# A change to a kernel

A Trainium2 kernel in raw Bass. Each change is traced through the code before it is run; then its result is given, and at the end why.

## The inputs

From the reference program:

~~~python
kernel_name = 'mk_vit_tower_cls_d1_tok_img768_r4_0d3323'
~~~

The reference program's inputs, by name, type and shape:

~~~text
x: float32 [16, 128, 128, 3]
cls_tok: float32 [1, 1, 192]
L0_tok_W: float32 [768, 192]
L0_tok_b: float32 [192]
L0_attn_w_qkv: float32 [192, 768]
L0_attn_temp: float32 [12, 1]
L0_attn_w_out: float32 [768, 192]
L0_attn_b_out: float32 [192]
L0_ffn_ln1_g: float32 [192]
L0_ffn_ln1_b: float32 [192]
L0_ffn_W1: float32 [768, 192]
L0_ffn_b1: float32 [768]
L0_ffn_ln2_g: float32 [768]
L0_ffn_ln2_b: float32 [768]
L0_ffn_W2: float32 [192, 768]
L0_ffn_b2: float32 [192]
L0_ffn_sparsity: float32 []
~~~

## The kernel

This version passes the check below. Parts that the changes do not touch are left out, as marked.

~~~python
from contextlib import ExitStack
import numpy as np
import concourse.bass as bass
from concourse import mybir
from concourse.alu_op_type import AluOpType as ALU
ACT = mybir.ActivationFunctionType
AX = mybir.AxisListType
F32 = mybir.dt.float32
BF16 = mybir.dt.bfloat16
I32 = mybir.dt.int32
F16 = mybir.dt.float16
U16 = mybir.dt.uint16
P = 128
BATCH = 16
PATCHES = 64
SEQ = PATCHES + 1
D = 192
HALF = D // 2
HID = 768
C = HID // P
HEADS = 12
IPT = P // PATCHES
TILES = BATCH // IPT
EPS = 1e-5
N_W = HID * D
WCOLS = N_W // P
HI_ROUNDS = 15
LO_ROUNDS = 16
ROUNDS = HI_ROUNDS + LO_ROUNDS
FOLD = SEQ // 2
BIG = 3.0e38
LIFT = 2.0 ** 127
ROUND_MAGIC = 1.5 * 2.0 ** 23
MCH = WCOLS // P
ONES_CH = 2
# ... lines 36 to 42 stand in the diff
def head_row(h):
    c = h // 2
    return 32 * (c % 4) + 2 * (c // 4) + h % 2
def vit_block(nc, x_t, cls_tok, tok_w, rows3, w_qkv, temp_cols, w_out, ln1_gb, w1_flat, w1_t, b1,
              ln2_gb, w2_t, sparsity, head_cols, rows_ident, out):
    ctx = ExitStack()
    with ctx:
# ... lines 50 to 53 left out
        def sem(name):
            return ctx.enter_context(nc.semaphore(name))
# ... lines 56 to 59 left out
        wqkv_sb = sb("wqkv_sb", [HALF, 2, HID])
        wout_sb = sb("wout_sb", [P, C, D])
        temp_sb = sb("temp_sb", [P, C, 32])
        ln1gb_sb = sb("ln1gb_sb", [HALF, 2, 2])
# ... lines 64 to 77 left out
        hT_all = sb("hT_all", [HALF, 2, TILES * P + 1])
# ... lines 79 to 107 left out
        yT = sb("yT", [HALF + 1, 2, 2, P + BATCH])
        w1q = sb("w1q", [HALF + 1, 2, HID])
        w1t_sb = sb("w1t_sb", [HALF, 2, HID])
        w1neg = sb("w1neg", [HALF, 2, HID])
        gb1_s = sb("gb1_s", [HALF, 2, 2])
        gb2_s = sb("gb2_s", [P, 2, C])
# ... lines 114 to 117 left out
        bet_b = sb("bet_b", [P, C, P])
# ... lines 119 to 130 left out
        absw = sb("absw", [P, 2, WCOLS])
        hi16 = sb("hi16", [P, 2, WCOLS], U16)
        lo16 = sb("lo16", [P, 2, WCOLS], U16)
        wide = sb("wide", [P, 2, WCOLS])
        cmask = sb("cmask", [P, 2, WCOLS], BF16)
# ... lines 136 to 147 left out
        sel = sb("sel", [P, 12, 2])
# ... lines 149 to 156 left out
        cnt_all = ps_c[:, 4:6]
# ... lines 158 to 166 left out
        ffn_in = sem("ffn_in")
# ... lines 168 to 209 left out
        yn_turned = sem("yn_turned")
        yT_ready = sem("yT_ready")
        crow_in_h1 = sem("crow_in_h1")
        hid_done = sem("hid_done")
# ... lines 214 to 226 left out
        part_copied = sem("part_copied")
        count_done = sem("count_done")
        base_ready = sem("base_ready")
# ... lines 230 to 236 stand in the diff
        tern_step = sem("tern_step")
        scale_ready = sem("scale_ready")
        gb_ready = sem("gb_ready")
        w2g_ready = sem("w2g_ready")
        bet_ready = sem("bet_ready")
# ... lines 242 to 244 left out
        N_FFN = 4
        CLS = TILES
        JOBS = [(t, 0, P) for t in range(TILES)]
        JOBS.insert(CLS_WITH + 1, (CLS, P, BATCH))
        NJ = len(JOBS)
        starts = [EARLY + TILES + sum(map(len, ATTN_PLAN[:i])) for i in range(len(ATTN_PLAN))]
        rounds_of = {i: {place: starts[i] + k for k, place in enumerate(places)}
                     for i, places in enumerate(ATTN_PLAN)}
        block = ctx.enter_context(nc.Block())
        def job(i):
            t, col, n = JOBS[i]
            return t, CLS_WITH if t == CLS else t, col, n, h1c[:] if t == CLS else h1[:, t, :]
        def last_job(t):
            return t + 2 if t >= CLS_WITH else t + 1
        def width(t):
            return P + BATCH if t == CLS_WITH else P
        def stores_before(i, j):
            return sum(1 if t == CLS else IPT for t, _, _ in JOBS[i:j:2])
        @block.sync
        def _(sp):
# ... lines 265 to 274 left out
            sp.dma_start(w1t_sb[:], w1_t).then_inc(ffn_in, 16)
            sp.dma_start(w1q[HALF:HALF + 1, 1, :], b1).then_inc(ffn_in, 16)
            sp.dma_start(ln1gb_sb[:], ln1_gb).then_inc(ffn_in, 16)
            sp.dma_start(ln2gb_sb[:], ln2_gb).then_inc(ffn_in, 16)
# ... lines 279 to 292 left out
        def ffn_turn_bank(j):
            return ps_c if j % 2 == 0 else ps_l
# ... lines 295 to 301 left out
        def _(pe):
# ... lines 303 to 319 left out
            def embed(t, ks):
                if ks[0] == 0:
                    if t == 0:
                        pe.wait_ge(tokw_in, 16)
                    if t >= 3:
                        pe.wait_ge(h0_ready, t - 2)
                    pe.wait_ge(x_in[t], 16)
                dst = embed_bank(t)[:, 0:D]
                for k in ks:
                    last = nc.tensor.matmul(dst, x_sb[:, t, k, :], tokw_sb[:, k, :],
                                            start=(k == 0), stop=(k == C - 1))
                if ks[-1] == C - 1:
                    last.then_inc(tok_done, 1)
# ... lines 333 to 341 left out
            def project(t, cs):
                if cs[0] == 0:
                    pe.wait_ge(hT_ready, t + 2)
                    if t == 0:
                        pe.wait_ge(wqkv_in, 16)
                    else:
                        pe.wait_ge(w_copied, t)
                n = P + 1 if t == 0 else P
                at = t * P + (t > 0)
                for c in cs:
                    for k in range(2):
                        last = nc.tensor.matmul(ps_w[:, c // 3, (c % 3) * n:(c % 3 + 1) * n],
                                                wqkv_sb[:, k, c * P:(c + 1) * P], hT_all[:, k, at:at + n],
                                                start=(k == 0), stop=(k == 1))
                if cs[-1] == C - 1:
                    last.then_inc(w_done, 1)
# ... lines 358 to 371 left out
            def spread(t, cs):
                if cs[0] == 0:
                    pe.wait_ge(pi_ready, t + 1)
                    if t == 0:
                        pe.wait_ge(h0_ready, TILES)
                        pe.wait_ge(hT_ready, TILES + 1)
                    else:
                        pe.wait_ge(inv_sum_ready, t)
                for c in cs:
                    last = nc.tensor.matmul(ps_b[:, c // 3, (c % 3) * 2 * (SEQ + 1):(c % 3 + 1) * 2 * (SEQ + 1)],
                                            hrows_sb[:, c, :], pi[:, :, :].rearrange("h b n -> h (b n)"),
                                            start=True, stop=True)
                if cs[-1] == C - 1:
                    last.then_inc(spread_done, 1)
            def combine(t, cs):
                if cs[0] == 0:
                    pe.wait_ge(oT_ready, t + 1)
                    if t == 0:
                        pe.wait_ge(attn_in, 16 * N_ATTN)
                    if t >= 1:
                        pe.wait_ge(h1_ready, t)
                for c in cs:
                    last = nc.tensor.matmul(ps_o[:, 0:D], oT[:, t % 2, c, :], wout_sb[:, c, :],
                                            start=(c == 0), stop=(c == C - 1))
                if cs[-1] == C - 1:
                    last.then_inc(out_done, 1)
# ... lines 398 to 404 left out
            def beta_row():
                pe.wait_ge(tern_step, 4)
                pe.wait_ge(bet_ready, 1)
# ... lines 408 to 415 left out
            def turn_yn(t):
                pe.wait_ge(yn_ready, t + 1)
                if t == 0:
                    pe.wait_ge(gb_ready, 2)
                if t == 1:
                    pe.wait_ge(exp_done, 2 * TILES)
                if t >= 2:
                    pe.wait_ge(yT_ready, 2 * (t - 1))
                if t == CLS_WITH:
                    pe.wait_ge(ync_ready, 1)
                bank = ffn_turn_bank(t)
                for k in range(2):
                    at = 128 + k * width(t)
                    last = nc.tensor.transpose(bank[0:HALF, at:at + P], yn[:, t % 2, k * HALF:(k + 1) * HALF], ident)
                    if t == CLS_WITH:
                        last = nc.tensor.transpose(bank[0:HALF, at + P:at + P + BATCH],
                                                   ync[:, k * HALF:(k + 1) * HALF], ident[0:BATCH, 0:BATCH])
                last.then_inc(yn_turned, 1)
            def hidden(t):
                n = width(t)
                pe.wait_ge(yT_ready, 2 * (t + 1))
                if t == 0:
                    pe.wait_ge(tern_step, 2)
# ... lines 439 to 443 left out
                for c in range(C):
                    for k in range(2):
                        last = nc.tensor.matmul(hidden_bank(t)[:, c // 3, (c % 3) * n:(c % 3 + 1) * n],
                                                w1q[0:HALF + k, k, c * P:(c + 1) * P], yT[0:HALF + k, t % 2, k, 0:n],
                                                start=(k == 0), stop=(k == 1))
                last.then_inc(hid_done, 1)
            def contract(i):
                _, ht, at, n, _ = job(i)
# ... lines 452 to 459 left out
                for c in range(C):
                    nc.tensor.matmul(dst[0:n, 0:D + 1], gl[:, ht % 2, c, at:at + n], w2g[:, c, :],
                                     start=(c == 0), stop=(c == C - 1))
                pe.wait_ge(gsum_ready, ht + 1)
                nc.tensor.matmul(dst[0:n, D + 1:D + 2], gsum[:, ht % 2, at:at + n], ones[:, 0:1],
                                 start=True, stop=True).then_inc(ffn_done, 1)
            pe.wait_ge(ones_set, 4)
            embed(0, range(C))
            for r in range(EARLY):
                count(r)
                embed(1, range(3 * r, 3 * r + 3))
                total(r)
# ... lines 472 to 490 stand in the diff
            for s in range(TILES):
                rr = rounds_of.get(s, {})
                ahead = s + 1 < TILES
# ... lines 494 to 499 left out
                if 1 <= s < TILES - 1:
                    project(s + 1, range(1, 2))
                if 0 in rr:
                    total(rr[0])
                if ahead:
                    project(s + 1, range(2 if s > 0 else 4, 5))
                if 1 in rr:
                    count(rr[1])
                if ahead:
# ... lines 509 to 535 stand in the diff
                if s + 2 < TILES:
                    project(s + 2, range(0, 1))
            turn_yn(0)
            hidden(0)
            combine(TILES - 2, range(C))
# ... lines 541 to 544 left out
            combine(TILES - 1, range(C))
# ... lines 546 to 558 left out
        def _(act):
# ... lines 560 to 565 left out
            def signs_of(r):
# ... lines 567 to 570 left out
                with nc.allow_low_precision(reason="whole numbers up to WCOLS are exact in float16"):
                    nc.scalar.activation(signs[:], keys[:, 1, ONES_COLS:], ACT.Sign, bias=cand[:, 1:2], scale=-1.0,
                                         accum_out=part[:, 1:2])
            def copy_part(r):
                act.wait_ge(part_done, r + 1)
                nc.scalar.copy(part[:, 0:4:3], cnt_part).then_inc(part_copied, 1)
            def copy_hT(f):
                act.wait_ge(hn_turned, f + 1)
                src = turn_bank(f)[0:HALF, 0:2 * P].rearrange("p (k n) -> p k n", k=2)
                if f == 0:
                    nc.scalar.copy(hT_all[:, :, P:P + 1], src[:, :, 0:1]).then_inc(hT_ready, 1)
                else:
                    at = (f - 1) * P + (f > 1)
                    nc.scalar.copy(hT_all[:, :, at:at + P], src).then_inc(hT_ready, 1)
# ... lines 585 to 594 left out
            def square_w(t):
# ... lines 596 to 598 left out
                for src, at in w_parts(t):
                    last = nc.scalar.activation(at(wsq), src, ACT.Square)
                last.then_inc(wsq_ready, 1)
            def copy_w(t):
                if t >= 2:
                    act.wait_ge(wwp_ready, t - 1)
                for src, at in w_parts(t):
                    last = nc.scalar.copy(at(w_s), src)
                last.then_inc(w_copied, 1)
            def exps(t):
                act.wait_ge(nmx_ready, t + 1)
                for b in range(IPT):
                    nc.scalar.activation(ex[:, b, :], ps_l[:, b * SEQ:(b + 1) * SEQ], ACT.Exp, bias=nmx[:, b:b + 1],
                                         accum_out=sm[:, b:b + 1]).then_inc(exp_done, 1)
            def scale_pi(t):
                act.wait_ge(rsm_ready, t + 1)
                if t >= 1:
                    act.wait_ge(spread_done, t)
# ... lines 617 to 622 stand in the diff
                if t >= 2:
                    act.wait_ge(ffn_done, last_job(t - 2))
                src = hidden_bank(t)[:, :, 0:3 * n].rearrange("p k (c n) -> p k c n", n=n)
                dst = gl[:, t % 2, :, 0:n].rearrange("p (k c) n -> p k c n", k=2)
# ... lines 627 to 631 left out
            def gamma_w2():
                act.wait_ge(gb_ready, 2)
                act.wait_ge(tern_step, 4)
                for c in range(C):
                    nc.scalar.activation(w2g[:, c, 0:D], w2q[:, c, :], ACT.Copy, scale=gb2_s[:, 0, c:c + 1])\
                        .then_inc(w2g_ready, 1)
            for r in range(EARLY):
                signs_of(r)
                copy_part(r)
            for t in range(TILES):
                r = EARLY + t
# ... lines 643 to 654 stand in the diff
                    nc.scalar.activation(hi_value[:, m, :], hi16[:, m, :], ACT.Copy, scale=65536.0)\
                        .then_inc(hi_value_ready, 1)
                if t in (1, 2):
                    m = t - 1
                    nc.scalar.activation(absw[:, m, :], flat[m], ACT.Abs, accum_out=asum[:, m:m + 1])\
                        .then_inc(abs_done, 1)
            for s in range(TILES):
                rr = rounds_of.get(s, {})
                ahead = s + 1 < TILES
# ... lines 664 to 674 left out
                if ahead:
                    square_w(s + 1)
                if s == LAST_ROUNDS:
                    copy_part(ROUNDS)
                if 2 in rr:
                    signs_of(rr[2])
                    copy_part(rr[2])
                if ahead:
                    copy_w(s + 1)
# ... lines 684 to 692 stand in the diff
            def rstd_front(f):
                i = f % 2
                n = BATCH if f == 0 else P
# ... lines 696 to 698 left out
                nc.gpsimd.tensor_scalar(rs0[0:n, i, 0:1], mv0[0:n, i, 1:2], EPS, None, ALU.add).then_inc(rs0_step, 1)
# ... lines 700 to 702 left out
            def add_bias(f):
                pool.wait_ge(hn_ready, f + 1)
                if f == 0:
                    nc.gpsimd.tensor_tensor(h0c[:], h0c[:], bout_sb[0:BATCH, :], ALU.add).then_inc(bias_in_h0, 1)
                else:
                    nc.gpsimd.tensor_tensor(h0[:, f - 1, :], h0[:, f - 1, :], bout_sb, ALU.add)\
                        .then_inc(bias_in_h0, 1)
            def spread_cls():
                pool.wait_ge(wcls_copied, 1)
                for i in range(2):
                    for b in range(IPT):
# ... lines 714 to 716 left out
                        nc.gpsimd.tensor_tensor(
                            wsq[:, i, :, :, PATCHES].rearrange("p k (c b) -> p k c b", b=IPT)[:, :, :, b],
                            wcls[:], wcls[:], ALU.mult).then_inc(wcls_spread, 1)
            def dots(t):
# ... lines 721 to 723 left out
                nc.gpsimd.tensor_tensor(wwp[:], w_s[:, t % 2], wp[:, t % 2], ALU.mult).then_inc(wwp_ready, 1)
                pool.wait_ge(wwp_ready, t + 1)
                nc.gpsimd.tensor_tensor(wwp[:, :, :, 0:FOLD], wwp[:, :, :, 0:FOLD], wwp[:, :, :, SEQ - FOLD:SEQ],
                                        ALU.add).then_inc(wwp_folded, 1)
            def plus_one(t):
                pool.wait_ge(ds_ready, t + 1)
                pool.wait_ge(inv_sum_ready, t + 1)
                nc.gpsimd.tensor_tensor(att[:, 0, :], ds[:], inv_sum[:], ALU.mult).then_inc(att_step, 1)
                pool.wait_ge(att_step, 2 * t + 1)
                nc.gpsimd.tensor_scalar(att[:, 1, :], att[:, 0, :], -1.0, -1.0, ALU.mult, ALU.add)\
                    .then_inc(att_step, 1)
            def attend(t):
                pool.wait_ge(att_ready, t + 1)
                if t >= 2:
                    pool.wait_ge(out_done, t - 1)
                src = wp[:, t % 2].rearrange("p k j n -> p (k j) n")
                dst = oT[:, t % 2, :, :].rearrange("p c (b n) -> p (c b) n", b=IPT)
                nc.gpsimd.tensor_tensor(dst, src[:, :, 0:PATCHES],
                                        att[:, 2, :].unsqueeze(2).to_broadcast([P, 12, PATCHES]), ALU.mult)\
                    .then_inc(oT_ready, 1)
                nc.gpsimd.tensor_tensor(ocls[:, :, IPT * t:IPT * (t + 1)],
                                        src[:, :, PATCHES].rearrange("p (c b) -> p c b", b=IPT),
                                        att[:, 2, :].rearrange("p (c b) -> p c b", b=IPT), ALU.mult)\
                    .then_inc(ocls_ready, 1)
            def rstd_mid(t):
                n = BATCH if t == CLS else P
                pool.wait_ge(st1_step, 2 * t + 2)
                nc.gpsimd.tensor_scalar(rs1[0:n, t, 0:1], mv1[0:n, t, 1:2], 1.0 + EPS, EPS * EPS, ALU.mult, ALU.add)\
# ... lines 752 to 755 left out
            def moments(i):
# ... lines 757 to 761 left out
                nc.gpsimd.tensor_tensor(ms[0:n, b, 0:1], mom[0:n, b, 0:1], mom[0:n, b, 0:1], ALU.mult)\
                    .then_inc(ms_step, 1)
                pool.wait_ge(ms_step, 5 * i + 1)
                nc.gpsimd.tensor_tensor(ms[0:n, b, 1:2], mom[0:n, b, 1:2], ms[0:n, b, 0:1], ALU.subtract)\
                    .then_inc(ms_step, 1)
                pool.wait_ge(ms_step, 5 * i + 2)
                nc.gpsimd.tensor_scalar(ms[0:n, b, 0:1], ms[0:n, b, 1:2], 0.0, EPS, ALU.max, ALU.add)\
# ... lines 769 to 773 left out
                nc.gpsimd.tensor_tensor(ms[0:n, b, 3:4], mom[0:n, b, 0:1], ms[0:n, b, 2:3], ALU.mult)\
                    .then_inc(ms_step, 1)
            def add_crow(i):
# ... lines 777 to 782 left out
                nc.gpsimd.tensor_tensor(h, h, crow[0:n, :], ALU.add).then_inc(crow_in_h1, 1)
# ... lines 784 to 786 left out
            pool.wait_ge(row_in, 32)
            rstd_front(0)
            add_bias(0)
# ... lines 790 to 807 stand in the diff
            for i in range(NJ):
                add_crow(i)
                moments(i)
        @block.vector
        def _(dve):
# ... lines 813 to 819 left out
            nc.vector.memset(yT[HALF:HALF + 1, :, 1, :], 1.0).then_inc(memsets, 1)
# ... lines 821 to 828 left out
            def q_op(ins):
                steps[0] += 1
                ins.then_inc(q_step, 1)
                dve.wait_ge(q_step, steps[0])
            def col(i):
                return qs[:, i:i + 1]
            q_op(nc.vector.tensor_scalar(col(0), q_sb[:], float(N_W - 1), None, ALU.mult))
            q_op(nc.vector.tensor_scalar(col(1), col(0), ROUND_MAGIC, None, ALU.add))
            q_op(nc.vector.tensor_scalar(col(1), col(1), ROUND_MAGIC, None, ALU.subtract))
            q_op(nc.vector.tensor_tensor(col(2), col(1), col(0), ALU.is_gt))
            q_op(nc.vector.tensor_tensor(col(2), col(1), col(2), ALU.subtract))
            q_op(nc.vector.tensor_scalar(col(4), col(2), 0.0, float(N_W - 1), ALU.max, ALU.min))
            q_op(nc.vector.tensor_scalar(col(8), col(4), 2.0, None, ALU.mult))
            q_op(nc.vector.tensor_tensor(col(3), col(0), col(2), ALU.subtract))
            q_op(nc.vector.tensor_scalar(col(6), col(3), -1.0, 1.0, ALU.mult, ALU.add))
            q_op(nc.vector.tensor_scalar(col(7), col(3), 0.0, None, ALU.is_gt))
            q_op(nc.vector.tensor_tensor(col(7), col(2), col(7), ALU.add))
            q_op(nc.vector.tensor_scalar(col(5), col(7), 0.0, float(N_W - 1), ALU.max, ALU.min))
# ... lines 847 to 851 left out
            def step(r):
                return 2.0 ** ((HI_ROUNDS if r < HI_ROUNDS else ROUNDS) - 1 - r)
            def masks(r):
# ... lines 855 to 859 left out
                nc.vector.tensor_scalar(cmask[:, 1, 0:ONES_COLS], keys[:, 1, 0:ONES_COLS], cand[:, 1:2], None,
                                        ALU.is_lt).then_inc(mask_ready, 1)
                set_base(r)
            def set_base(r):
                nc.vector.tensor_scalar(base[:, r % 2, :], cand[:], step(r) / 2, None, ALU.subtract).then_inc(base_ready, 1)
# ... lines 865 to 868 left out
            def next_cand(r):
                dve.wait_ge(rise_ready, r + 1)
                dve.wait_ge(base_ready, r + 1)
                nc.vector.tensor_tensor(cand[:], base[:, r % 2, :], rise[:], ALU.add).then_inc(cand_ready, 1)
            def next_masks(r):
# ... lines 874 to 877 left out
                elif r + 1 < ROUNDS:
# ... lines 879 to 881 left out
                    nc.vector.tensor_scalar(cmask[:, 1, 0:ONES_COLS], keys[:, 1, 0:ONES_COLS], rise[:, 1:2],
                                            base[:, r % 2, 1:2], ALU.subtract, ALU.is_lt).then_inc(mask_ready, 1)
                    dve.wait_ge(cand_ready, cands(r + 1))
                    set_base(r + 1)
            def low_keys():
                nc.vector.tensor_tensor(hi_f[:], cand[:], cand_off[:], ALU.subtract).then_inc(low_step, 1)
                dve.wait_ge(low_step, 1)
                nc.vector.tensor_scalar(hi_top[:], hi_f[:], 65536.0, None, ALU.mult).then_inc(low_step, 1)
                dve.wait_ge(low_step, 2)
                dve.wait_ge(hi_value_ready, 2)
                for m in range(2):
                    v = flat[m].bitcast(U16).rearrange("p (n e) -> p n e", e=2)
                    nc.vector.scalar_tensor_tensor(wide[:, m, :], hi_value[:, m, :], hi_top[:, m:m + 1], v[:, :, 0],
                                                   ALU.subtract, ALU.add).then_inc(low_step, 1)
# ... lines 896 to 910 left out
            def take_tok(t):
                dve.wait_ge(tok_done, t + 1)
                src = embed_bank(t)[:, 0:D]
                nc.vector.tensor_tensor(h0[:, t, :], src, tokb_sb, ALU.add).then_inc(h0_ready, 1)
            def norm_front(f):
# ... lines 916 to 921 left out
                nc.vector.tensor_scalar(hn[0:n, i, :], src, mv0[0:n, i, 0:1], rs0[0:n, i, 1:2],
                                        ALU.subtract, ALU.mult).then_inc(hn_ready, 1)
            def temp_cols_in():
                dve.wait_ge(attn_in, 16 * N_ATTN)
                nc.vector.tensor_tensor(tcols[:], hcols_sb[:], temp_sb[:], ALU.mult).then_inc(tcols_ready, 1)
            def norms(t):
                dve.wait_ge(wsq_ready, t + 1)
                if t == 0:
                    dve.wait_ge(wcls_spread, 4 * IPT)
                nc.vector.tensor_reduce(n2[:], wsq[:, t % 2].rearrange("p k j n -> p (k j) n"), AX.X, ALU.add)\
                    .then_inc(norm_step, 1)
            def guard_norms(t):
                dve.wait_ge(norm_step, 3 * t + 1)
                nc.vector.tensor_scalar(inv[:, 0, :], n2[:], 1e-24, None, ALU.max).then_inc(norm_step, 1)
            def invert_norms(t):
                dve.wait_ge(norm_step, 3 * t + 2)
                nc.vector.reciprocal(inv[:, 1, :], inv[:, 0, :]).then_inc(norm_step, 1)
            def place_norms(t):
                dve.wait_ge(norm_step, 3 * t + 3)
                if t == 0:
                    dve.wait_ge(tcols_ready, 1)
                if t >= 1:
                    dve.wait_ge(logits_done, t)
                nc.vector.tensor_tensor(invm[:, :, :].rearrange("p (c b) h -> p c b h", b=IPT),
                                        tcols[:, :, :].unsqueeze(2).to_broadcast([P, C, IPT, 32]),
                                        inv[:, 1, :].rearrange("p (c b) -> p c b", b=IPT).unsqueeze(3)
                                        .to_broadcast([P, C, IPT, 32]), ALU.mult).then_inc(invm_ready, 1)
            def row_max(t):
                dve.wait_ge(logits_done, t + 1)
                nc.vector.tensor_reduce(nmx[:], ps_l[:, 0:IPT * SEQ].rearrange("p (b n) -> p b n", n=SEQ),
                                        AX.X, ALU.max, negate=True).then_inc(nmx_ready, 1)
            def soft_scale(t):
                dve.wait_ge(exp_done, 2 * (t + 1))
                nc.vector.reciprocal(rsm[:], sm[:]).then_inc(rsm_ready, 1)
            def sum_guard(t):
                dve.wait_ge(pi_scaled, 2 * (t + 1))
                nc.vector.tensor_scalar(sp[:, 1, :], sp[:, 0, :], 1e-8, None, ALU.add).then_inc(sp_ready, 1)
            def invert_sum(t):
                dve.wait_ge(sp_ready, t + 1)
                nc.vector.reciprocal(pi[:, :, SEQ], sp[:, 1, :]).then_inc(pi_ready, 1)
            def spread_view():
                return ps_b[:, :, 0:6 * (SEQ + 1)].rearrange("p k (j n) -> p k j n", n=SEQ + 1)
            def weigh(t):
                dve.wait_ge(spread_done, t + 1)
                dve.wait_ge(w_copied, t + 1)
                if t >= 2:
                    dve.wait_ge(ocls_ready, t - 1)
                nc.vector.tensor_tensor(wp[:, t % 2], w_s[:, t % 2], spread_view()[:, :, :, 0:SEQ], ALU.mult)\
                    .then_inc(wp_ready, 1)
                if t >= 1:
                    dve.wait_ge(att_step, 2 * t)
                nc.vector.tensor_copy(inv_sum[:].rearrange("p (k j) -> p k j", k=2), spread_view()[:, :, :, SEQ])\
                    .then_inc(inv_sum_ready, 1)
            def sum_dots(t):
                dve.wait_ge(wwp_folded, t + 1)
                if t >= 1:
                    dve.wait_ge(att_step, 2 * t)
                nc.vector.tensor_reduce(ds[:], wwp[:, :, :, 0:SEQ - FOLD].rearrange("p k j n -> p (k j) n"),
                                        AX.X, ALU.add).then_inc(ds_ready, 1)
            def invert_att(t):
                dve.wait_ge(att_step, 2 * t + 2)
                if t >= 1:
                    dve.wait_ge(ocls_ready, t)
                nc.vector.reciprocal(att[:, 2, :], att[:, 1, :]).then_inc(att_ready, 1)
            def take_out(t):
                n = P if t < TILES else BATCH
                src = h0[:, t, :] if t < TILES else h0c[:]
                dve.wait_ge(out_done, t + 1)
                dve.wait_ge(bias_in_h0, min(t + 2, TILES + 1))
                nc.vector.tensor_tensor(h1[:, t, :] if t < TILES else h1c[:], ps_o[0:n, 0:D], src, ALU.add)\
                    .then_inc(h1_ready, 1)
            def stats_mid(t):
                n = P if t < TILES else BATCH
                dve.wait_ge(h1_ready, t + 1)
                nc.vector.bn_stats(st1[0:n, t % 2, :], h1[:, t, :] if t < TILES else h1c[:]).then_inc(st1_step, 1)
            def aggr_mid(t):
                n = P if t < TILES else BATCH
                dve.wait_ge(st1_step, 2 * t + 1)
                nc.vector.bn_aggr(mv1[0:n, t, :], st1[0:n, t % 2, :]).then_inc(st1_step, 1)
            done = [0]
# ... lines 1002 to 1009 stand in the diff
                sel_op(nc.vector.tensor_copy(bits[:, 1, :], hi_f[:]))
                sel_op(nc.vector.tensor_scalar(bits[:, 2, :], bits[:, 1, :], 16, None, ALU.logical_shift_left))
                sel_op(nc.vector.tensor_tensor(bits[:, 3, :], bits[:, 2, :], bits[:, 0, :], ALU.bitwise_or))
                dve.wait_ge(abs_done, 2)
                for m in range(2):
# ... lines 1015 to 1047 stand in the diff
            def ternary_2():
                nc.vector.tensor_scalar(w2neg, w2f_sb[:], below(1), None, ALU.is_lt).then_inc(tern_step, 1)
                dve.wait_ge(tern_step, 3)
                nc.vector.scalar_tensor_tensor(w2q, w2f_sb[:], above(1), w2neg,
                                               ALU.is_gt, ALU.subtract).then_inc(tern_step, 1)
            def scale_gb():
                dve.wait_ge(scale_ready, 1)
                dve.wait_ge(ffn_in, 16 * N_FFN)
# ... lines 1056 to 1065 stand in the diff
                nc.vector.tensor_scalar(cg[:], ps_t[:, D:2 * D], -1.0, None, ALU.mult).then_inc(rows_ready, 1)
            def norm_mid(t):
                src, dst, n = (h1c[:], ync[:], BATCH) if t == CLS else (h1[:, t, :], yn[:, t % 2, :], P)
                dve.wait_ge(rs1_step, 2 * t + 2)
                if 2 <= t < TILES:
# ... lines 1071 to 1086 stand in the diff
                if t >= 2:
                    dve.wait_ge(ffn_done, last_job(t - 2))
                nc.vector.tensor_reduce(gsum[:, t % 2, 0:n], glsq[:, t % 2, :, 0:n].rearrange("p c n -> p n c"),
                                        AX.X, ALU.add).then_inc(gsum_ready, 1)
            def take_moments(i):
# ... lines 1092 to 1095 left out
                nc.vector.tensor_scalar(mom[0:n, i % 2, :], contract_bank(i)[0:n, D:D + 2], 1.0 / HID, None, ALU.mult)\
                    .then_inc(mom_ready, 1)
            def finish(i):
# ... lines 1099 to 1104 left out
                nc.vector.scalar_tensor_tensor(fin[0:n, b, :], cg[0:n, :], ms[0:n, b, 3:4], h, ALU.mult, ALU.add)\
                    .then_inc(fin_step, 1)
                dve.wait_ge(fin_step, 2 * i + 1)
                nc.vector.scalar_tensor_tensor(fin[0:n, b, :], contract_bank(i)[0:n, 0:D], ms[0:n, b, 2:3],
                                               fin[0:n, b, :], ALU.mult, ALU.add).then_inc(fin_step, 1)
# ... lines 1110 to 1113 left out
            for r in range(EARLY):
                test(r)
                next_cand(r)
                next_masks(r)
                if r == 0:
                    norm_front(0)
            for t in range(TILES):
# ... lines 1121 to 1144 stand in the diff
                    next_masks(before[3])
                if s >= 1 and 3 not in before:
                    weigh(s - 1)
                row_max(s)
                if 3 in before:
                    weigh(s - 1)
                soft_scale(s)
# ... lines 1152 to 1154 left out
                if s == 1:
                    nc.vector.tensor_scalar(w_scale[:], asum_all, 1.0 / N_W, None, ALU.mult).then_inc(scale_ready, 1)
                    sum_guard(s)
                    invert_sum(s)
                if 0 in rr:
                    next_masks(rr[0])
                if s != 1:
                    sum_guard(s)
                if s >= 3:
                    take_out(s - 3)
                if s != 1:
                    invert_sum(s)
                if s >= 3:
                    stats_mid(s - 3)
                    aggr_mid(s - 3)
                if 1 in rr:
                    test(rr[1])
                    next_cand(rr[1])
# ... lines 1173 to 1223 stand in the diff
            aggr_mid(CLS)
            norm_mid(CLS)
            for t in range(TILES):
                take_moments(last_job(t) - 1 - (t == CLS_WITH))
                if t + 3 < TILES:
                    norm_mid(t + 3)
# ... lines 1230 to 1237 stand in the diff
def kernel(x, cls_tok, L0_tok_W, L0_tok_b, L0_attn_w_qkv, L0_attn_temp, L0_attn_w_out, L0_attn_b_out, L0_ffn_ln1_g,
           L0_ffn_ln1_b, L0_ffn_W1, L0_ffn_b1, L0_ffn_ln2_g, L0_ffn_ln2_b, L0_ffn_W2, L0_ffn_b2, L0_ffn_sparsity):
    import concourse.bacc as _bacc
# ... lines 1241 to 1248 left out
    for h in range(HEADS):
        at = slice(h % 2 * PATCHES, (h % 2 + 1) * PATCHES)
        head_cols[at, h // 2, head_row(h) % 32] = 1
        head_rows[head_row(h), h // 2, at] = 1
        temp_cols[h // 2, head_row(h) % 32] = np.asarray(L0_attn_temp).reshape(-1)[h]
    ins = {
# ... lines 1255 to 1258 left out
        "w_qkv": chunks(L0_attn_w_qkv, HALF),
        "temp_cols": temp_cols,
        "w_out": chunks(L0_attn_w_out, P),
        "ln1_gb": np.stack([np.asarray(a).reshape(2, HALF).T for a in (L0_ffn_ln1_g, L0_ffn_ln1_b)], axis=1),
        "w1_flat": np.asarray(L0_ffn_W1).reshape(P, WCOLS),
        "w1_t": chunks(np.asarray(L0_ffn_W1).T, HALF),
# ... lines 1265 to 1273 left out
    for name, a in ins.items():
# ... lines 1275 to 1281 left out
~~~

## The check

Each version is built for the chip and then run in the instruction-level simulator with its race detector on. The run must end, and the outputs must be finite and agree with the reference within bounds. A version can fail by a data race, a semaphore race, a deadlock, NaN or inf, wrong values, a read of memory that it has not written, or a refusal by the build. The simulator fills memory that was never written with NaN and refuses most reads of bytes that still belong to an earlier tile. The race detector takes semaphore waits and drains, with what follows from them, as order. Queue order serves between TensorE's matmuls and transposes, except in the row-tile case below; on another engine it does not order a compute instruction's write after an earlier compute instruction's read, whatever the distance. It also counts as data races, when nothing orders them, two engines on one PSUM bank and 32-partition quadrant, reads included; two matmuls from different row tiles of one tiling mode into one bank and quadrant; and two Pool instructions in which different Q7 cores both read or both write the same 16 partitions, the cores being counted from each operand's start partition. A wait on an engine's compute instruction covers its earlier compute instructions. Most reads of SBUF or PSUM bytes last written under another tensor's name are refused, padding included.

## Change 1, to the kernel above

~~~diff
--- before.py
+++ after.py
@@ -36,7 +36,7 @@
 ONES_COLS = ONES_CH * P
 EARLY = 2
 ATTN_PLAN = [(0, 1, 2, 3), (0, 2, 3), (0, 1, 2, 3), (0, 1, 2, 3), (0, 1, 2, 3), (0, 1)]
-assert EARLY + TILES + sum(map(len, ATTN_PLAN)) == ROUNDS
+assert EARLY + TILES + sum(map(len, ATTN_PLAN)) == ROUNDS and len(ATTN_PLAN) == TILES - 2
 LAST_ROUNDS = len(ATTN_PLAN) - 1
 PROJECT_0 = 2
 CLS_WITH = 3
@@ -230,7 +230,7 @@
         rise_ready = sem("rise_ready")
         hi_value_ready = sem("hi_value_ready")
         low_step = sem("low_step")
-        sel_step2 = sem("sel_step2")
+        select_step = sem("select_step")
         next_ready = sem("next_ready")
         next_all = sem("next_all")
         thresh_ready = sem("thresh_ready")
@@ -472,19 +472,15 @@
             pe.wait_ge(consts_in, 16)
             for t in range(TILES):
                 if 1 <= t < TILES - 1:
-                    embed(t + 1, range(3, C))
+                    embed(t + 1, range(2, C))
                 if t + 2 < TILES:
-                    embed(t + 2, range(0, 3))
-                if t == PROJECT_0:
-                    project(0, range(0, 3))
-                elif t == TILES - 2:
-                    project(1, range(0, 1))
-                elif t == TILES - 1:
-                    project(1, range(1, 4))
+                    embed(t + 2, range(0, 2))
+                if PROJECT_0 <= t < PROJECT_0 + 3:
+                    project(0, range(2 * (t - PROJECT_0), 2 * (t - PROJECT_0) + 2))
+                elif t >= TILES - 2:
+                    project(1, range(2 * (t - TILES + 2), 2 * (t - TILES + 2) + 2))
                 count(EARLY + t)
                 turn_hn(t)
-                if t == PROJECT_0 + 1:
-                    project(0, range(3, C))
                 total(EARLY + t)
             logits(0)
             turn_hn(TILES)
@@ -509,27 +505,30 @@
                     project(s + 1, range(5, C))
                 if 1 in rr:
                     total(rr[1])
+                early = 3 if rr else C
                 if s >= 2:
-                    combine(s - 2, range(0, 3))
+                    combine(s - 2, range(0, early))
                 if s == LAST_ROUNDS:
                     count(ROUNDS, both=True)
                     total(ROUNDS, both=True)
-                spread(s, range(0, 1))
+                at = C - 1 if s == 1 else 1
+                spread(s, range(0, at))
                 if 2 in rr:
                     count(rr[2])
-                spread(s, range(1, 2))
+                spread(s, range(at, at + 1))
                 if 2 in rr:
                     total(rr[2])
-                spread(s, range(2, C))
-                if s >= 2:
+                if at + 1 < C:
+                    spread(s, range(at + 1, C))
+                if s >= 2 and rr:
                     combine(s - 2, range(3, 4))
                 if 3 in rr:
                     count(rr[3])
-                if s >= 2:
+                if s >= 2 and rr:
                     combine(s - 2, range(4, 5))
                 if 3 in rr:
                     total(rr[3])
-                if s >= 2:
+                if s >= 2 and rr:
                     combine(s - 2, range(5, C))
                 if ahead:
                     logits(s + 1)
@@ -617,6 +616,20 @@
                 for b in range(IPT):
                     nc.scalar.activation(pi[:, b, 0:SEQ], ex[:, b, :], ACT.Copy, scale=rsm[:, b:b + 1],
                                          accum_out=sp[:, 0, b:b + 1]).then_inc(pi_scaled, 1)
+            def spread_beta():
+                act.wait_ge(gb_ready, 2)
+                nc.scalar.copy(bet_b[:], gb2_s[:, 1, :].unsqueeze(2).to_broadcast([P, C, P])).then_inc(bet_ready, 1)
+            def take_yT(t):
+                n = width(t)
+                act.wait_ge(yn_turned, t + 1)
+                if t == 0:
+                    act.wait_ge(gb_ready, 2)
+                if t >= 2:
+                    act.wait_ge(hid_done, t - 1)
+                for k in range(2):
+                    nc.scalar.activation(yT[0:HALF, t % 2, k, 0:n], ffn_turn_bank(t)[0:HALF, 128 + k * n:128 + (k + 1) * n],
+                                         ACT.Identity, scale=gb1_s[:, 0, k:k + 1], bias=gb1_s[:, 1, k:k + 1])\
+                        .then_inc(yT_ready, 1)
             def gelu(t):
                 n = width(t)
                 act.wait_ge(hid_done, t + 1)
@@ -643,12 +656,11 @@
                 signs_of(r)
                 copy_part(r)
                 copy_hT(t)
-                if t == PROJECT_0 + 2:
+                if t == PROJECT_0 + 3:
                     act.wait_ge(w_done, 1)
                     nc.scalar.copy(wcls[:], ps_w[:, :, 0:3 * (P + 1)].rearrange("p k (c n) -> p k c n", n=P + 1)
                                    [:, :, :, P]).then_inc(wcls_copied, 1)
                     square_w(0)
-                if t == PROJECT_0 + 3:
                     copy_w(0)
                 if t >= TILES - 2:
                     m = t - (TILES - 2)
@@ -684,9 +696,15 @@
                 if 3 in rr:
                     signs_of(rr[3])
                     copy_part(rr[3])
+            act.wait_ge(memsets, 3)
+            take_yT(0)
+            spread_beta()
+            take_yT(1)
             gelu(0)
             gamma_w2()
             for t in range(1, TILES):
+                if t + 1 < TILES:
+                    take_yT(t + 1)
                 gelu(t)
         @block.gpsimd
         def _(pool):
@@ -790,18 +808,18 @@
             for t in range(TILES):
                 rstd_front(t + 1)
                 add_bias(t + 1)
-                if t == PROJECT_0 + 2:
+                if t == PROJECT_0 + 3:
                     spread_cls()
             for t in range(TILES):
                 dots(t)
                 if t >= 2:
                     rstd_mid(t - 2)
-                plus_one(t)
-                attend(t)
                 if t == LAST_ROUNDS:
                     pool.wait_ge(next_ready, 1)
                     nc.gpsimd.partition_all_reduce(sel[:, 2, :], sel[:, 1, :], P, bass.bass_isa.ReduceOp.max)\
                         .then_inc(next_all, 1)
+                plus_one(t)
+                attend(t)
             rstd_mid(TILES - 2)
             rstd_mid(TILES - 1)
             rstd_mid(CLS)
@@ -1002,8 +1020,8 @@
             s_lo = bits[:, 3, :].bitcast(F32)
             def sel_op(ins):
                 done[0] += 1
-                ins.then_inc(sel_step2, 1)
-                dve.wait_ge(sel_step2, done[0])
+                ins.then_inc(select_step, 1)
+                dve.wait_ge(select_step, done[0])
             def lower_statistic():
                 dve.wait_ge(cand_ready, ROUNDS + 2)
                 sel_op(nc.vector.tensor_tensor(bits[:, 0, :], cand[:], cand_off[:], ALU.subtract))
@@ -1015,33 +1033,46 @@
                     last = nc.vector.tensor_scalar(cmask[:, m, :], absw[:, m, :], s_lo[:, m:m + 1], LIFT,
                                                    ALU.is_le, ALU.mult)
                 last.then_inc(mask_ready, 1)
-            def next_statistic():
-                for m in range(2):
-                    nc.vector.tensor_tensor_reduce(out=wide[:, m, :], in0=cmask[:, m, :], in1=absw[:, m, :],
-                                                   scale=1.0, scalar=BIG, op0=ALU.add, op1=ALU.min,
-                                                   accum_out=sel[:, 0, m:m + 1]).then_inc(sel_step2, 1)
-                    done[0] += 1
-                dve.wait_ge(sel_step2, done[0])
+            def smallest_above(m):
+                nc.vector.tensor_tensor_reduce(out=wide[:, m, :], in0=cmask[:, m, :], in1=absw[:, m, :],
+                                               scale=1.0, scalar=BIG, op0=ALU.add, op1=ALU.min,
+                                               accum_out=sel[:, 0, m:m + 1]).then_inc(select_step, 1)
+            def negate_next():
+                dve.wait_ge(select_step, 6)
                 nc.vector.tensor_scalar(sel[:, 1, :], sel[:, 0, :], -1.0, None, ALU.mult).then_inc(next_ready, 1)
-            def thresholds():
+            def compare_counts():
                 dve.wait_ge(count_done, ROUNDS + 1)
-                sel_op(nc.vector.tensor_scalar(sel[:, 3, :], cnt_all, 0.5, col(5), ALU.mult, ALU.is_gt))
-                sel_op(nc.vector.tensor_tensor(sel[:, 4, :], sel[:, 3, :], s_lo, ALU.mult))
-                sel_op(nc.vector.tensor_scalar(sel[:, 5, :], sel[:, 3, :], 1.0, None, ALU.subtract))
-                sel_op(nc.vector.tensor_scalar(sel[:, 8, :], s_lo, col(6), None, ALU.mult))
+                nc.vector.tensor_scalar(sel[:, 3, :], cnt_all, 0.5, col(5), ALU.mult, ALU.is_gt).then_inc(select_step, 1)
+            def choose_low():
+                dve.wait_ge(select_step, 7)
+                nc.vector.tensor_tensor(sel[:, 4, :], sel[:, 3, :], s_lo, ALU.mult).then_inc(select_step, 1)
+                nc.vector.tensor_scalar(sel[:, 5, :], sel[:, 3, :], 1.0, None, ALU.subtract).then_inc(select_step, 1)
+                nc.vector.tensor_scalar(sel[:, 8, :], s_lo, col(6), None, ALU.mult).then_inc(select_step, 1)
+            def choose_next():
                 dve.wait_ge(next_all, 1)
-                sel_op(nc.vector.tensor_tensor(sel[:, 6, :], sel[:, 5, :], sel[:, 2, :], ALU.mult))
-                sel_op(nc.vector.tensor_tensor(sel[:, 7, :], sel[:, 4, :], sel[:, 6, :], ALU.add))
-                sel_op(nc.vector.tensor_scalar(sel[:, 9, :], sel[:, 7, :], col(3), None, ALU.mult))
-                sel_op(nc.vector.tensor_tensor(sel[:, 10, :], sel[:, 8, :], sel[:, 9, :], ALU.add))
-                sel_op(nc.vector.tensor_scalar(sel[:, 11, :], sel[:, 10, :], -1.0, None, ALU.mult))
+                dve.wait_ge(select_step, 9)
+                nc.vector.tensor_tensor(sel[:, 6, :], sel[:, 5, :], sel[:, 2, :], ALU.mult).then_inc(select_step, 1)
+            def take_chosen():
+                dve.wait_ge(select_step, 11)
+                nc.vector.tensor_tensor(sel[:, 7, :], sel[:, 4, :], sel[:, 6, :], ALU.add).then_inc(select_step, 1)
+            def weigh_chosen():
+                dve.wait_ge(select_step, 12)
+                nc.vector.tensor_scalar(sel[:, 9, :], sel[:, 7, :], col(3), None, ALU.mult).then_inc(select_step, 1)
+            def threshold():
+                dve.wait_ge(select_step, 13)
+                nc.vector.tensor_tensor(sel[:, 10, :], sel[:, 8, :], sel[:, 9, :], ALU.add).then_inc(select_step, 1)
+            def negative_threshold():
+                dve.wait_ge(select_step, 14)
+                nc.vector.tensor_scalar(sel[:, 11, :], sel[:, 10, :], -1.0, None, ALU.mult).then_inc(select_step, 1)
             def above(m, n=P):
                 return sel[0:n, 10, m:m + 1]
             def below(m, n=P):
                 return sel[0:n, 11, m:m + 1]
+            def negatives_1():
+                dve.wait_ge(ffn_in, 16 * N_FFN)
+                dve.wait_ge(select_step, 15)
+                nc.vector.tensor_scalar(w1neg[:], w1t_sb[:], below(0, HALF), None, ALU.is_lt).then_inc(tern_step, 1)
             def ternary_1():
-                dve.wait_ge(ffn_in, 16 * N_FFN)
-                nc.vector.tensor_scalar(w1neg[:], w1t_sb[:], below(0, HALF), None, ALU.is_lt).then_inc(tern_step, 1)
                 dve.wait_ge(tern_step, 1)
                 nc.vector.scalar_tensor_tensor(w1q[0:HALF], w1t_sb[:], above(0, HALF), w1neg[:],
                                                ALU.is_gt, ALU.subtract).then_inc(tern_step, 1)
@@ -1056,10 +1087,6 @@
                 nc.vector.tensor_scalar(gb1_s[:], ln1gb_sb[:], w_scale[0:HALF, 0:1], None, ALU.mult)\
                     .then_inc(gb_ready, 1)
                 nc.vector.tensor_scalar(gb2_s[:], ln2gb_sb[:], w_scale[:, 1:2], None, ALU.mult).then_inc(gb_ready, 1)
-            def spread_beta():
-                dve.wait_ge(gb_ready, 2)
-                nc.vector.tensor_copy(bet_b[:], gb2_s[:, 1, :].unsqueeze(2).to_broadcast([P, C, P]))\
-                    .then_inc(bet_ready, 1)
             def common_rows():
                 dve.wait_ge(rows_done, 1)
                 nc.vector.tensor_tensor(crow[:], ps_t[:, 0:D], b2_sb, ALU.add).then_inc(rows_ready, 1)
@@ -1071,16 +1098,6 @@
                     dve.wait_ge(yn_turned, t - 1)
                 nc.vector.tensor_scalar(dst, src, mv1[0:n, t, 0:1], rs1[0:n, t, 1:2], ALU.subtract, ALU.mult)\
                     .then_inc(ync_ready if t == CLS else yn_ready, 1)
-            def take_yT(t):
-                n = width(t)
-                dve.wait_ge(yn_turned, t + 1)
-                if t >= 2:
-                    dve.wait_ge(hid_done, t - 1)
-                for k in range(2):
-                    nc.vector.tensor_scalar(yT[0:HALF, t % 2, k, 0:n],
-                                            ffn_turn_bank(t)[0:HALF, 128 + k * n:128 + (k + 1) * n],
-                                            gb1_s[:, 0, k:k + 1], gb1_s[:, 1, k:k + 1], ALU.mult, ALU.add)\
-                        .then_inc(yT_ready, 1)
             def sum_squares(t):
                 n = width(t)
                 dve.wait_ge(glsq_ready, t + 1)
@@ -1121,24 +1138,23 @@
                 take_tok(t)
                 test(EARLY + t)
                 stats_front(t + 1)
-                if t == PROJECT_0 + 4:
+                if t == PROJECT_0 + 5:
                     guard_norms(0)
                 next_cand(EARLY + t)
-                if t == PROJECT_0 + 4:
+                if t == PROJECT_0 + 5:
                     invert_norms(0)
                 aggr_front(t + 1)
                 next_masks(EARLY + t)
-                if t == PROJECT_0 + 4:
+                if t == PROJECT_0 + 5:
                     place_norms(0)
                 norm_front(t + 1)
                 if t == PROJECT_0 + 1:
                     temp_cols_in()
-                if t == PROJECT_0 + 3:
+                if t == PROJECT_0 + 4:
                     norms(0)
-            for s in range(TILES):
-                rr = rounds_of.get(s, {})
+            for s in range(LAST_ROUNDS + 1):
+                rr = rounds_of[s]
                 before = rounds_of.get(s - 1, {})
-                ahead = s + 1 < TILES
                 if 3 in before:
                     test(before[3])
                     next_cand(before[3])
@@ -1173,51 +1189,74 @@
                     next_masks(rr[1])
                 if s == LAST_ROUNDS:
                     lower_statistic()
-                elif s == LAST_ROUNDS + 1:
-                    next_statistic()
-                if ahead:
-                    norms(s + 1)
+                norms(s + 1)
                 if 2 in rr:
                     test(rr[2])
-                if ahead:
-                    guard_norms(s + 1)
+                guard_norms(s + 1)
                 if 2 in rr:
                     next_cand(rr[2])
-                if ahead:
-                    invert_norms(s + 1)
+                invert_norms(s + 1)
                 if 2 in rr:
                     next_masks(rr[2])
-                if ahead:
-                    place_norms(s + 1)
+                place_norms(s + 1)
                 if s >= 1:
                     sum_dots(s - 1)
                     invert_att(s - 1)
-                if s == LAST_ROUNDS + 1:
-                    thresholds()
-                elif s == LAST_ROUNDS + 2:
-                    scale_gb()
-                    ternary_1()
-                    norm_mid(0)
-            weigh(TILES - 1)
-            take_yT(0)
+            s = TILES - 2
+            scale_gb()
+            weigh(s - 1)
+            row_max(s)
+            take_out(s - 3)
+            stats_mid(s - 3)
+            soft_scale(s)
+            aggr_mid(s - 3)
+            smallest_above(0)
+            sum_guard(s)
+            smallest_above(1)
+            invert_sum(s)
+            negate_next()
+            norms(s + 1)
+            compare_counts()
+            guard_norms(s + 1)
+            choose_low()
+            invert_norms(s + 1)
+            choose_next()
+            place_norms(s + 1)
+            take_chosen()
+            sum_dots(s - 1)
+            weigh_chosen()
+            take_out(s - 2)
+            threshold()
+            stats_mid(s - 2)
+            negative_threshold()
+            invert_att(s - 1)
+            aggr_mid(s - 2)
+            norm_mid(0)
+            weigh(s)
+            row_max(s + 1)
+            negatives_1()
+            soft_scale(s + 1)
+            ternary_1()
+            sum_guard(s + 1)
+            invert_sum(s + 1)
+            take_out(s - 1)
+            stats_mid(s - 1)
+            sum_dots(s)
+            aggr_mid(s - 1)
+            norm_mid(1)
+            invert_att(s)
             ternary_2()
-            take_out(TILES - 3)
-            stats_mid(TILES - 3)
-            aggr_mid(TILES - 3)
-            spread_beta()
-            norm_mid(1)
-            take_yT(1)
-            take_out(TILES - 2)
-            stats_mid(TILES - 2)
-            aggr_mid(TILES - 2)
-            sum_dots(TILES - 1)
+            weigh(s + 1)
+            take_out(s)
+            stats_mid(s)
             norm_mid(2)
-            invert_att(TILES - 1)
+            aggr_mid(s)
+            sum_dots(s + 1)
             common_rows()
-            take_yT(2)
-            take_out(TILES - 1)
-            stats_mid(TILES - 1)
-            aggr_mid(TILES - 1)
+            invert_att(s + 1)
+            take_out(s + 1)
+            stats_mid(s + 1)
+            aggr_mid(s + 1)
             sum_squares(0)
             take_out(CLS)
             stats_mid(CLS)
@@ -1230,8 +1269,6 @@
                 finish(last_job(t) - 1 - (t == CLS_WITH))
                 if t + 1 < TILES:
                     sum_squares(t + 1)
-                if t + 3 < TILES:
-                    take_yT(t + 3)
                 if t == CLS_WITH:
                     take_moments(last_job(t) - 1)
                     finish(last_job(t) - 1)
~~~

### Trace

**1. Hunks in order.**
- The assert gains `len(ATTN_PLAN) == TILES - 2`; `sel_step2` becomes `select_step`.
- PE front loop: `embed` splits at 2, `project(0)` runs two chunks at t=2,3,4, and `project(1)` runs two at t=6,7 (ps_w).
- PE attention loop: `combine` is whole when `rr` is empty (ps_o), and `spread(1)` splits at 5 (ps_b).
- ACT gains `spread_beta` (bet_b) and `take_yT` (yT, reading ps_c/ps_l). `square_w(0)` moves to t=5, and a `memsets` wait is added.
- Pool: `spread_cls` moves to t=5, and the all-reduce goes before `plus_one(5)`.
- DVE: the selection is split into small functions, the loop stops at s=5, and the tail is straight-line.

**2. Constants.** ATTN_PLAN has six entries, and TILES = 16/2 = 8, so 6 = 8-2. The rounds are 2+8+(4+3+4+4+4+2) = 31 = ROUNDS. `rounds_of[s]` exists for s=0..5. Entry 5 has no place 3, so s=6 has no leftover `before[3]`.

**3. Chunk coverage.** `embed(1)` is finished in the EARLY loop. At t=0, embed(2) does 0..1; t=1 does embed(2) 2..5 and embed(3) 0..1; t=6 does embed(7) 2..5. `project(0)` takes 0-1, 2-3, 4-5. `project(1)` takes 0-1, 2-3, then at s=0 `range(4, 5)` and `range(5, C)`. `spread(1)` takes 0..4, then 5, and the guard skips the empty range. Each chunk is issued once, and each `C - 1` increment appears once.

**4. Does moving tile 0's squares close a cycle?** ACT at t=5 waits `w_done` 1, given by PE at t=4, then does `copy_w(0)`. PE's `project(1)` at t=6 needs `w_copied` 1. Pool at t=5 does `add_bias(6)` (hn_ready 7, from DVE t=5), then `spread_cls`. DVE needs `wcls_spread` 8 only in `norms(0)` at the end of t=6. The increments are 2·2·2 = 8 = `4 * IPT`. `guard_norms`, `invert_norms` and `place_norms` fall at t=7, ahead of `logits(0)`. Nothing points backward.

**5. Counting `select_step`.** `lower_statistic` gives 4 and the two `smallest_above` calls give 6, which `negate_next` awaits. `compare_counts` gives 7; `choose_low` waits 7 and reaches 10. `choose_next` reads row 5, whose writer is increment 9, and waits 9. It gives 11; the later waits of 11, 12, 13, 14 and 15 each name the producer. All increments are on the one strict-FIFO DVE queue, so no foreign increment can meet a wait.

**6. Does `smallest_above` read cmask too soon?** It has no wait of its own on the masks. Between lies `guard_norms(6)`, with `dve.wait_ge(norm_step, 3 * t + 1)`, value 19, from `norms(6)` issued after the mask writes. That wait covers them. `abs_done` 2 was awaited before. The Trainium skill's Vector engine page says DRAIN does not make a same-engine read-after-write safe, so this semaphore is what matters.

**7. Pool's all-reduce ahead of `plus_one(5)`.** It needs `negate_next`. Earlier in the DVE tail, `weigh(5)` needs att_step 10 (`plus_one(4)`), spread_done 6 and ocls_ready 4. `take_out(3)` needs out_done 4. Pool's own `rstd_mid(3)` needs st1_step 8, from `aggr_mid(3)`, which precedes `negate_next`. Then `choose_next` gets `next_all`; `sum_dots(5)` needs wwp_folded 6, from `dots(5)` before the reduce. `invert_att(5)` follows `plus_one(5)`. No cycle.

**8. Rest of the attention tail.** PE at s=6 runs `combine(4)` before `spread(6)`: oT_ready 5 and h1_ready 4 (`take_out(3)`) are early enough. `take_out(4)` needs that combine; `combine(5)` at s=7 needs `invert_att(5)` and `take_out(4)`, both before `weigh(6)`. `row_max(7)` follows `place_norms(7)` and logits(7). `weigh(7)` waits spread_done 8 and att_step 14; `invert_att(6)` precedes it. Stats alternate 3..7 then CLS, so each `st1_step` value keeps its meaning. `nmx`, `rsm` and `pi` rewrites follow waits on exp_done 14, pi_scaled 14 and spread_done 7.

**9. `take_yT` on ACT.** Scale and bias are [96,1] SBUF columns, the source is PSUM and the destination SBUF: legal. `gb_ready` 2 orders `gb1_s`; `yn_turned` orders the bank. yT's row 96 is a DVE memset, formerly carried to PE by DVE's `yT_ready`; `act.wait_ge(memsets, 3)` now supplies it, though the other memset increments are left out. Buffer reuse waits `hid_done` t-1. `turn_yn(2)` waits yT_ready 2, matching two increments per tile.

**10. Does `take_yT(1)` before `gelu(0)` stall?** It needs `turn_yn(1)`. In the old DVE order `take_yT(1)` preceded `take_out(6)`, which `combine(7)` awaits, so `turn_yn(1)` must stand before `combine(7)` in the omitted PE lines. Later, old `take_yT(t+3)` preceded `sum_squares(t+2)`, so each turn precedes the contraction needing the corresponding gelu. The new ACT order fits that.

**11. `common_rows` now precedes `invert_att(7)`.** If the rows were issued by PE after `combine(7)`, this would hang: combine(7) needs attend(7), which needs `invert_att(7)`. Omitted lines stand between `combine(6)` and `combine(7)`, and can hold the rows. The printed lines leave this open.

**12. Lost ordering through DVE's `yT_ready`.** The old `yT_ready` 2 implied that `weigh(7)` had finished reading ps_b; the new one does not. Does `hidden(1)` overwrite that bank? `hidden_bank` and five lines inside `hidden` are left out, as is its place relative to `combine(7)`. If it follows `combine(7)`, oT_ready 8 covers `weigh(7)` through `plus_one(7)`. For ps_w, ACT's own `copy_w(7)` precedes `take_yT`. No printed line shows a collision.

**13. PSUM readers elsewhere.** `compare_counts` reads ps_c; `turn_yn(0)` waits for `yn_ready` 1, issued later on DVE, so the read has ended. `turn_yn(1)` into ps_l waits exp_done 16, which follows `row_max(7)`. `beta_row` waits `bet_ready`, now from ACT after `gb_ready` 2.

**14. Weighing.** No certain fault emerges. The riskiest new access is ACT's `take_yT`, closed by `yn_turned`, `gb_ready` and `memsets`. Residual risks are a ps_b race at `hidden(1)` and a hang at `common_rows`, both depending on omitted lines. The forecast is a pass.

Verdict before the run: it passes the check (chance of passing: 71 in 100).

### Result

The version passed the check.

## Why change 1 passed

A near version deadlocked:

~~~text
DeadlockException: Deadlock detected!
simulate(): machine quiescent with 5 timeline(s) still parked — deadlock:
  Core 0: DVE waits for PE, PE waits for DVE.
  Core 0: DVE is stuck at I-2722 (EventSemaphore, just before kernel.py:1008): out_done (Sem152) is 5 and must be >= 6. PE I-1053 (Matmult, kernel.py:394) would add 1, but comes 9 instructions after I-1044, where PE is stuck; 3 more instructions would add to it.
  Core 0: PE is stuck at I-1044 (EventSemaphore, just before kernel.py:381): pi_ready (Sem141) is 7 and must be >= 8. DVE I-2725 (Reciprocal, kernel.py:978) would add 1, but comes 2 instructions after I-2722, where DVE is stuck.
[cut]
~~~

From that version to this one:

~~~diff
--- before.py
+++ after.py
@@ -506,6 +506,7 @@
                 if 1 in rr:
                     total(rr[1])
+                early = 3 if rr else C
                 if s >= 2:
-                    combine(s - 2, range(0, 3))
+                    combine(s - 2, range(0, early))
                 if s == LAST_ROUNDS:
                     count(ROUNDS, both=True)
@@ -520,13 +521,13 @@
                 if at + 1 < C:
                     spread(s, range(at + 1, C))
-                if s >= 2:
+                if s >= 2 and rr:
                     combine(s - 2, range(3, 4))
                 if 3 in rr:
                     count(rr[3])
-                if s >= 2:
+                if s >= 2 and rr:
                     combine(s - 2, range(4, 5))
                 if 3 in rr:
                     total(rr[3])
-                if s >= 2:
+                if s >= 2 and rr:
                     combine(s - 2, range(5, C))
                 if ahead:
@@ -1238,6 +1239,6 @@
             ternary_1()
             sum_guard(s + 1)
+            invert_sum(s + 1)
             take_out(s - 1)
-            invert_sum(s + 1)
             stats_mid(s - 1)
             sum_dots(s)
~~~

The tightest place is the end of the attention tail, where PE and DVE each feed the other. DVE's `take_out(s - 1)` with s = 6 is `take_out(5)`, which waits `out_done` 6. That increment comes from the last chunk of `combine(5)`, issued at PE's s = 7. `spread(7)` waits `pi_ready` 8, given by `invert_sum(7)`.

Here `rounds_of` has no entry 7, so `rr` is empty and `early = 3 if rr else C` makes `combine(5)` whole before `spread(7)`. In the DVE tail, `invert_sum(s + 1)` stands before `take_out(s - 1)`. Neither engine waits for something behind the other's wait.

The near version had both reversed. Chunks 3 to 5 of `combine(5)` came after `spread(7)`, and `invert_sum(s + 1)` after `take_out(s - 1)`. The message shows that cycle: DVE held with `out_done` at 5, needing 6; PE held with `pi_ready` at 7, needing 8; each increment behind the other's stuck wait. By the printed order either edit alone would break this cycle (not run).

The deciding rule comes from the code and the message: a semaphore wait holds everything behind it on its queue, so two engines must not each queue the other's increment behind such a wait.

On a chip. No chip run of this version is shown, and a pass in the simulator leaves that open.

The trace in hindsight. The forecast was right. Step 8 came nearest: it puts `combine(4)` before `spread(6)` and finds the inputs of `combine(5)` early enough. It never sets `combine(5)` against `spread(7)`, nor `invert_sum(7)` against `take_out(5)`, the pair that hung in the near version.

Steps 10, 11 and 12 rest partly on left-out PE lines, and step 4's count of `wcls_spread` and step 9's `memsets` partly on lines not printed. The pass settles step 11's possible hang at `common_rows` and, for the checker's race detector, step 12's possible ps_b race. Step 14 names `take_yT` as the riskiest access; the near run points instead to the PE and DVE order around `pi_ready` and `out_done`.

To carry over. When a loop's tail is unrolled on one engine and its order changed, set each wait beside the other engine's queue for the same tile, and check that the increment it needs is not behind a wait on something issued later here.
